# A change to a kernel

A Trainium2 kernel in raw Bass. Each change is traced through the code before it is run; then its result is given, and at the end why.

## The inputs

From the reference program:

~~~python
kernel_name = 'mk_decoder_preln_d1_seqx_r4_e81e9e'
~~~

The reference program's inputs, by name, type and shape:

~~~text
x: float32 [16, 256, 256]
ctx_1024: float32 [16, 256, 256]
L0_attn_W_qkv: float32 [16, 256, 48]
L0_attn_W_out: float32 [16, 16, 256]
L0_xattn_ifgate_w: float32 [16, 768]
L0_xattn_ifgate_b: float32 [16]
L0_xattn_outnorm_w: float32 [256]
L0_ffn_router_w: float32 [256, 8]
L0_ffn_router_b: float32 [8]
L0_ffn_expert_up: float32 [8, 1024, 256]
L0_ffn_expert_down: float32 [8, 256, 1024]
~~~

## The kernel

This version passes the check below. Parts that the changes do not touch are left out, as marked.

~~~python
import numpy as np
import concourse.bass as bass
from concourse import mybir
from contextlib import ExitStack
F32 = mybir.dt.float32
BF = mybir.dt.bfloat16
I32 = mybir.dt.int32
ALU = mybir.AluOpType
ACT = mybir.ActivationFunctionType
AX = mybir.AxisListType
B, S, D = 16, 256, 256
NT = B * 2
NH = 16
MH = 8
E = 8
TOK = B * S
NTILE = 71
REG = TOK + 128
XROWS = E * REG + (NTILE - TOK * 2 // 128) * 128
ROW = 260
NEG = -1.0e30
KF1 = 3
NQ = 3
LAG = 9
EARLY = 16
TBATCH = 9
ONES = float(np.array([0x3F803F80], np.uint32).view(np.float32)[0])
# ... lines 28 to 30 left out
    def __init__(self, sem, keys, step=1):
        self.sem = sem
        self.value = {k: step * (i + 1) for i, k in enumerate(keys)}
    def at(self, *key):
        return self.value.get(key, 0)
class Chain:
    def __init__(self, sem):
        self.sem, self.n = sem, 0
    def up(self):
        self.n += 1
        return 1
class Waits:
    def __init__(self, e):
        self.e, self.have = e, {}
    def wait_ge(self, sem, n):
        if n > self.have.get(id(sem), 0):
            self.have[id(sem)] = n
            self.e.wait_ge(sem, n)
def ok(b):
    return 0 <= b < B
ROUND = {
    "tensor": "AX:1 MG:1 S1:0:0 T0:1:0 PV:2 S1:0:1 QK:-1 T0:1:1 S0:0 VX:0 T2:1 GT:15 weights:1:2 A4:2",
    "vector": "Gp:16 weights:-2:0 A6s:4 weights:-1:1 S1:0:1 S0:0 VX:0 A4:2 weights:1:2 MG:0 AX:0 S1:-1:0 Gs:15 A0s:-3",
    "scalar": "PV:2 A0n:-2 QK:-1 T0:1:1 Gt:13 A6c:4 weights:-2:0 A6n:4 VX:0 T2:1 weights:-1:1 AX:0 GT:15 MG:0 T0:0:0",
    "gpsimd": "weights:0:2 split:0 T0:1:0 T0:1:1 split:0 GT:15 T2:1 A6c:4 A0s:-3 A6s:3",
    "sync": "GT:15 load:0 A4:3 AX:1 Go:16 queries:16 decays:16",
}
LIMITS = {"S1": (0, B - 1), "T0": (0, B - 1), "PV": (0, B - 2), "A0s": (0, B - 1), "A0n": (0, B - 1), "QK": (0, B - 1), "A6s": (0, B - 4),
          "A6n": (0, B - 4), "S0": (0, B - 1), "VX": (0, B), "T2": (0, B - 1), "A6c": (0, B - 4), "A4": (0, B - 2), "AX": (-2, B), "MG": (0, B)}
def words(line):
    for word in line.split():
        kind, lag, *u = word.split(":")
        yield kind, int(lag), int(u[0]) if u else 0
def attn_steps(engine):
    parts = 0
    for i in range(-4, B + 3):
        for kind, lag, u in words(ROUND[engine]):
            b = i - lag
            if kind == "load":
                if ok(b):
                    yield kind, 2 * b, 0
                    yield kind, 2 * b + 1, 0
            elif kind == "split":
                if ok(b):
                    yield kind, parts, 0
                    parts += 1
            elif kind not in LIMITS:
                if b == 0:
                    yield kind, u, 0
            elif LIMITS[kind][0] <= b <= LIMITS[kind][1]:
                yield kind, b, u
    yield "GE", 0, 0
    yield "PV", B - 1, 0
    yield "MG", B + 1, 0
    yield "A4", B - 1, 0
    yield "contexts", 0, 0
    yield "decays", 1, 0
    yield "queries", 1, 0
    yield "contexts", 1, 0
def attention_rest():
    z = B - 1
    return {(0, 0): (("A6s", z - 2), ("Mm", z), ("X1", z - 1), ("A6n", z - 2), ("A6c", z - 2)),
            (0, 1): (("A6s", z - 1), ("XQ", z - 2), ("A6n", z - 1), ("A6c", z - 1)), (0, 2): (("X1", z), ("A6s", z)),
            (1, 0): (("GA", z - 2), ("A6n", z)), (1, 1): (("XQ", z - 1), ("A6c", z)), (2, 0): (("XQ", z),), (2, 1): (("GA", z - 1),),
            (3, 0): (("GA", z), ("Gt", 1)), (3, 1): (("GT", 1),), (3, 2): (("Gs", 1),), (4, 2): (("GE", 1),), (5, 0): (("Gp", 1),),
            (5, 1): (("Go", 1),)}
def weight_chunks():
    loads, splits, pend, chunk = {}, {}, [], 32
    for i in range(B):
        new = range(chunk, chunk + (3 if i == B - 1 else 1 if i == 2 else 2))
        chunk = new.stop
        loads[i] = [c for c in new if c > 33]
        pend += new
        for u in range(3):
            if (u != 1 and (i, u) != (0, 0) or i == B - 1) and pend:
                splits.setdefault(i, []).append(pend.pop(0))
    return loads, splits
ORDER = {
    "tensor": "D:0:0 B6:4 R4:5 PV:1:1 S:0:0 rest:0:0 D:0:1 PV:1:2 rest:0:1 D:0:2 B5:3 S:0:1 PV:0:0 rest:0:2 B4:1 S:0:2",
    "vector": "B4x:2 rest:0:0 S:0:0 R5:5 R6:5 rest:0:1 B5s:2 S:0:1 rest:0:2 R2:4 B4:1 first:14 R3:4 S:0:2 R1:3",
    "scalar": "rest:0:2 split:0 B4p:2 D:0:0 B5n:3 split:0 rest:0:0 D:0:1 rest:0:1 split:0 R1:4 B3:1 B5:3 D:0:2",
    "gpsimd": "B4p:2 rest:0:0 sc:0 R6:5 split:0 split:0 sc:0 rest:0:1 sc:0 split:0 rest:0:2 B5s:2",
    "sync": "load:0 rest:0:2 B1:0:1 B1:-1:0 rest:0:0 B4o:2 rest:0:1 row:15",
}
def mlstm_steps(engine):
    z, a = B - 1, B - 2
    rest, (loads, splits) = attention_rest(), weight_chunks()
    done, ready, sent, part = set(), 0, 0, 0
    for i in range(B):
        for kind, lag, u in words(ORDER[engine]):
            b = i - lag
            if kind == "rest":
                for k, n in rest.get((i, u), ()):
                    yield k, n, 0
            elif kind == "load":
                for c in loads[i]:
                    yield kind, c, 0
            elif kind == "split":
                if splits[i]:
                    yield kind, splits[i].pop(0), 0
            elif kind == "sc":
                for _ in range(2):
                    if sent < ready:
                        yield kind, sent, 0
                        sent += 1
            elif kind in ("first", "row"):
                for j in range((8 if kind == "row" else 1) if b == 0 else 0):
                    yield kind, j, 0
            elif kind == "B1":
                if 1 < b < B:
                    yield kind, b, u
            elif ok(b) and (kind[0] != "R" or b % 2):
                done.add((kind, b, u))
                yield kind, b, u
# ... lines 145 to 154 left out
    for kind, n, *u in [*last, *tail]:
# ... lines 156 to 160 left out
        for _ in range(n):
            yield "moe", part - 1, 0
            part += 1
            if engine == "gpsimd" and part % 2 and sent < ready:
                yield "sc", sent, 0
                sent += 1
    assert engine != "gpsimd" or sent == ready == 64
def of(steps, kind):
    return [s[1:] for s in steps if s[0] == kind]
def build(nc, x, ctx_in, ctx_t, wqkv, wout, wg, bg, gain, wr, br, wup, wdn, cst, out):
    xs = nc.dram_tensor("xs_scr", (XROWS, ROW), F32, kind="Internal").ap()
    osc = nc.dram_tensor("o_scr", (B, D * S), F32, kind="Internal").ap()
    qsc = nc.dram_tensor("q_scr", (B, 128, 2048), BF, kind="Internal").ap()
    gsc = nc.dram_tensor("g_scr", (9, 128, 256), BF, kind="Internal").ap()
    st = ExitStack()
    with st:
        def sb(name, shape, dt, c=st):
            return c.enter_context(nc.sbuf_tensor(name, shape, dt))
        def sem(name):
            return st.enter_context(nc.semaphore(name))
        def sig(name, keys, step=1):
            return Signal(sem(name), keys, step)
        pairs = [st.enter_context(nc.psum_tensor(f"pair{i}", [128, 2, 512], F32)) for i in range(4)]
        banks = [pairs[i // 2][:, i % 2, :] for i in range(8)]
        XB = sb("XB", [128, NT, ROW], F32)
        WU = sb("WU", [128, E * 4096], BF)
        CF = sb("CF", [128, C_END], F32)
# ... lines 188 to 194 left out
        WR = sb("WR", [128, 2, 8], F32)
        BG = sb("BG", [128, 24], F32)
        EM = sb("EM", [128, 2, 128], F32)
        GN = sb("GN", [128, 2], F32)
        dsel = sb("dsel", [128, 2, 32], F32)
        stat = sb("stat", [128, 2, 2, 6], F32)
        LS = sb("LS", [128, 4, 2, 5], F32)
        STG = sb("STG", [128, 2, 512], F32)
# ... lines 203 to 206 left out
        def xb(b):
            return XB[:, 2 * b:2 * b + 2, 0:256]
        TEe = sb("TEe", [128, EARLY], F32)
        TEie = sb("TEie", [128, EARLY], I32)
        RBe = sb("RBe", [128, EARLY], F32)
        RBie = sb("RBie", [128, EARLY], I32)
        t8ie = sb("t8ie", [128, E], I32)
        PMe = sb("PMe", [128, E], F32)
# ... lines 215 to 217 left out
        K = sb("K", [128, NQ, 2, 2, 256], F32, ca)
        Q = sb("Q", [128, NQ, 2, 256], F32, ca)
        Mp = sb("Mp", [128, 2, 2, 4, 32], BF, ca)
        MT = sb("MT", [128, 2, 256], BF, ca)
# ... lines 222 to 228 left out
        On = sb("On", [128, 2, NH, 16], F32, ca)
        Mm = sb("Mm", [128, 2, 2, 256], F32, ca)
        QN = sb("QN", [128, 2, 256], F32, ca)
        CnT = sb("CnT", [128, 2, 256], F32, ca)
        SPL = sb("SPL", [128, 2, 2048], BF, ca)
        Gq = sb("Gq", [128, 512], F32, ca)
        G = Gq[:, :].rearrange("p (k t c) -> p k t c", k=2, t=2)
# ... lines 236 to 239 left out
        MM = sb("MM", [64, 256], F32, ca)
# ... lines 241 to 244 left out
        PT = sb("PT", [128, 4, 2048], F32, ca)
        WQf = PT[:, 0, 0:1536].rearrange("p (k c) -> p k c", k=2)
        WO = OTs[:, 0:2, :]
# ... lines 248 to 251 left out
        LR = sb("LR", [128, 2, 3, 2, 256], BF, cl)
        CX = sb("CX", [128, 2, 2, 256], F32, cl)
        Q1 = sb("Q1", [128, 3072], BF, cl)
        cl.close()
        NX, NY, NF = 8, 3, NTILE - EARLY
# ... lines 257 to 261 left out
        TE = sb("TE", [128, NF], F32)
        TEi = sb("TEi", [128, NF], I32)
        RBi = sb("RBi", [128, NF], I32)
        RB = sb("RB", [128, NF], F32)
# ... lines 266 to 270 left out
        WD = sb("WD", [128, E * 4096], BF)
        WDO = [*range(5), *range(8, 32), *range(5, 8)]
        QS = (WD[:, 5120:8192], Q1[:, :])
        QB = [q[:, 0:2048].rearrange("p (a h k c) -> p a h k c", a=2, h=2, k=2) for q in QS]
        QC = [q[:, 2048:3072].rearrange("p (h k c) -> p h k c", h=2, k=2) for q in QS]
        cb = ExitStack()
        OB = sb("OB", [128, 512], F32)
# ... lines 278 to 283 left out
        SD = sb("SD", [128, 3, 4, 256], F32, cb)
        cb.close()
        XS = XB[:, 0:NX, :]
# ... lines 287 to 293 left out
        XPARTS = ((0, 2), (2, 4), (4, 16), (16, 32))
        def x_lane(b):
            return l_x[next(i for i, (t0, t1) in enumerate(XPARTS) if t0 <= 2 * b < t1)]
# ... lines 297 to 301 left out
        def chunk(c):
            dst, src, width = (WU, wup, 128) if c < 32 else (WD, wdn, 256)
            k = c if c < 32 else WDO[c - 32]
            v = dst[:, 1024 * k:1024 * k + 1024].rearrange("p (a h w) -> p a h w", h=2, w=width)
            return src[:, 512 * k:512 * k + 512], v[:, :, 0, :], v[:, :, 1, :], STG[:, c % 2, :].rearrange("p (a w) -> p a w", w=width)
        lns = [s[:2] for s in dve_attn + dve_steps if s[0] in ("A0s", "A6s", "B5s")]
        LNK = {k: i % 4 for i, k in enumerate(lns)}
        ln_four_before = dict(zip(lns[4:], lns))
# ... lines 310 to 330 left out
        for kind, b, P in pe_attn:
            if kind in ("S1", "T0"):
                users += [(kind, b, P, u) for u in range(2)]
            elif kind in ("S0", "T2"):
                users += [(kind, b, u) for u in range(2)]
            elif kind in ("QK", "VX", "PV", "A4", "AX", "MG", "GT", "GE") or (kind, b) == ("weights", 2):
                users.append((kind, b))
        place = {u: i for i, u in enumerate(users)}
        def pair_of(*user):
            return pairs[place[user] % 4]
        def pair_free(w, *user):
            if place[user] >= 4:
                released(w, *users[place[user] - 4])
        def pair_left(w, k):
            released(w, *[u for i, u in enumerate(users) if i % 4 == k][-1])
        def released(w, kind, b, *u):
# ... lines 347 to 368 left out
            elif kind == "MG":
                w.wait_ge(mt_.sem, mt_.at(b))
                w.wait_ge(ga_.sem, ga_.at(b - 5))
            elif kind == "GT":
                w.wait_ge(g_act.sem, g_act.at("exp", b))
            elif kind == "GE":
                w.wait_ge(g_dve.sem, g_dve.at("em", b))
        def spl(b):
            return SPL[:, b % 2, :].rearrange("p (s h k c) -> p s h k c", s=2, h=2, k=2)
        def blk(n):
            return PT[:, n % 4, :]
        def high(t):
            return t.bitcast(BF).rearrange("p (c h) -> p c h", h=2)[:, :, 1]
# ... lines 382 to 388 left out
        UN = {u: i for i, u in enumerate(us)}
# ... lines 390 to 396 left out
        t_eb, t_ci, t_rb, l_ze = sem("t_eb"), sem("t_ci"), sem("t_rb"), sem("l_ze")
        tiles = [(j,) for j in range(NTILE)]
        halves = [(j, k) for j in range(NTILE) for k in range(2)]
        l_xs = [sem(f"l_xs{k}") for k in range(NX)]
        l_y = [sem(f"l_y{k}") for k in range(NY)]
        fT, fxh, fxl, fw, fdn, fy1, fy = (sig(n, tiles) for n in ("fT", "fxh", "fxl", "fw", "fdn", "fy1", "fy"))
        upm, gel, hhi, hlo = (sig(n, halves) for n in ("upm", "gel", "hhi", "hlo"))
        xtb, yb = banks[0], (banks[1], banks[4])
        parts = 8 * NTILE + LAG
        within = len(of(pe_steps, "moe")) - 1
        def upb(j, k):
            return banks[2 + k] if j < EARLY or j % 2 == 0 else banks[5 + k]
        def upb_before(j):
            return j - 1 if j <= EARLY else j - 2
        def table(first, last, j):
            return first[:, j:j + 1] if j < EARLY else last[:, j - EARLY:j - EARLY + 1]
        def xs_at(j):
            return 16 * (j // NX + 1)
        def y_at(j):
            return 16 * (j // NY + 1)
        ZS, ZD = pairs[0], pairs[1]
# ... lines 418 to 420 left out
        ISQ = float(1.0 / (32.0 ** 0.5))
        ISQ32 = float(1.0 / 32.0)
        EPS = 5e-5
        tb_users = [s[:2] for s in pe_steps if s[0] in ("X1", "XQ", "GA", "GT", "GE", "B4", "B5")]
        def tb_free(w, kind, b):
            i = tb_users.index((kind, b))
# ... lines 427 to 429 left out
            kind, b = tb_users[i - 1]
            if kind == "X1":
                w.wait_ge(x1_.sem, x1_.at(b))
            elif kind == "XQ":
                w.wait_ge(qnl.sem, qnl.at(b))
            elif kind == "GA":
                w.wait_ge(ga_.sem, ga_.at(b))
            elif kind == "GT":
                w.wait_ge(g_act.sem, g_act.at("exp", b))
            elif kind == "GE":
                w.wait_ge(g_dve.sem, g_dve.at("em", b))
            elif kind == "B4":
# ... lines 442 to 446 left out
        def small_read(kind, b):
            return {"B4": ("B4", b), "B6": ("R1", b + 1 - b % 2), "R4": ("R5", b)}[kind]
        def small_free(w, kind, b):
            own = small_reads.index(small_read(kind, b))
            for user in small_users[:small_users.index((kind, b))]:
                k, m = small_read(*user)
                if small_reads.index((k, m)) < own:
                    if k == "B4":
                        w.wait_ge(ms_.sem, ms_.at(m))
                    elif k == "R1":
                        w.wait_ge(rd1.sem, rd1.at(m))
                    else:
                        w.wait_ge(rd5.sem, rd5.at(m))
        def gate_rows(q):
            return slice(64 * q, 64 * q + 64)
        def lgp(b):
            c = 32 + 32 * (b // 2 % 2)
            return banks[7][:, c:c + 32]
        RV = CF[:, C_MASK + 64:C_MASK + 64 + 224].rearrange("p (k t c) -> p k t c", k=7, c=8)
        LG, PR, EQ, KY, O1, O2, TOT = (RV[:, k] for k in range(7))
        WV = WGf[:, :, :].rearrange("p a c -> p (a c)")
        MX, SM, KM, W2 = (WV[:, 32 + 4 * k:36 + 4 * k] for k in range(4))
        SS = WV[:, 48:56].rearrange("p (k t) -> p k t", k=2)
        CNT = WV[:, 56:64]
        MB = WV[:, 80:96].bitcast(BF)
        SLI = WV[:, 96:112].bitcast(I32).rearrange("p (r k t) -> p r k t", r=2, k=2)
        ek = CF[:, C_EK:C_EK + 8].rearrange("p (a c) -> p a c", a=1).broadcast_to([128, 4, E])
        def bt(v):
            return v.rearrange("p (t a) -> p t a", a=1).broadcast_to([128, 4, E])
        def tensor_attn(e, w):
            for kind, b, P in pe_attn:
                if kind == "weights" and b == 2:
                    pair_free(w, kind, b)
                    ps = pair_of(kind, b)
# ... lines 481 to 484 left out
                elif kind in ("S1", "S0"):
# ... lines 486 to 498 left out
                    for g in range(n):
                        a, par = (P, g) if kind == "S1" else (g // 2, g % 2)
                        q0 = 128 if kind == "S1" else 0
                        for j in range(4):
                            rows = slice(32 * j, 32 * j + 32)
                            t = e.matmul(out_[j // 2][:, j % 2, wd * g:wd * g + wd], high(Q[rows, r, a, q0:q0 + 128]),
                                         high(K[rows, r, par, a, 0:wd]), start=False, stop=g == n - 1, skip_group_check=True)
                            if g == n - 1 and j % 2:
                                t.then_inc((s1m if kind == "S1" else s0m).sem, 1)
                elif kind in ("T0", "T2"):
# ... lines 509 to 517 left out
                    for g in range(n):
# ... lines 519 to 524 left out
                        for j in range(4):
                            rows = slice(32 * j, 32 * j + 32)
                            o = out_[j // 2][:, j % 2, wd * g:wd * g + wd]
                            t = e.matmul(o, sel[rows, par, :], MT[rows, a, 256 - wd:256], start=False, stop=True, skip_group_check=True)
                            if g == n - 1 and j % 2:
                                t.then_inc((t0m if kind == "T0" else t2m).sem, 1)
                elif kind == "PV":
# ... lines 532 to 563 left out
                elif kind == "VX":
# ... lines 565 to 576 left out
                    if ok(b - 3):
                        m = b - 3
                        w.wait_ge(l_m[m % 2], 16 * (m // 2 + 1))
                        for dk in range(2):
                            for tt in range(2):
                                t = e.transpose(ps[:, 1, 256 * tt + 128 * dk:256 * tt + 128 * dk + 128], Mm[:, m % 2, dk, 128 * tt:128 * tt + 128], idf)
                        t.then_inc(mT.sem, 1)
                elif kind == "A4":
# ... lines 585 to 607 left out
                elif kind == "MG":
# ... lines 609 to 619 left out
                    if ok(b - 5):
                        tensor_gate_sums(e, w, b - 5, ps[:, 1, 0:32])
                elif kind == "GT":
                    pair_free(w, "GT", b)
                    tensor_gates(e, w, "GT", b, pair_of("GT", b)[:, 0, :])
                elif kind == "GE":
                    pair_free(w, "GE", b)
                    tensor_gates(e, w, "GE", b, pair_of("GE", b)[:, 0, :])
        def tensor_gates(e, w, kind, q, ps):
            if kind == "GT":
                w.wait_ge(g_act.sem, g_act.at("tanh", q))
                for k in range(2):
                    for tt in range(2):
                        t = e.transpose(ps[0:64, 256 * k + 128 * tt:256 * k + 128 * tt + 128], G[:, k, tt, gate_rows(q)], idf)
            else:
                w.wait_ge(g_act.sem, g_act.at("em", q))
                for tt in range(2):
                    t = e.transpose(ps[:, 64 * tt:64 * tt + 64], cs_[:, 128 * tt:128 * tt + 128], idf[0:64, 0:64])
            t.then_inc(g_pe.sem, 1)
# ... lines 639 to 652 left out
        def heads(u):
            if u < 2:
                return ((u, 0, 0, 0, 256),)
            return ((0, 1, 0, 128, 128), (1, 1, 128, 128, 128))
        def tensor_mlstm(e, w, experts):
            for kind, b, u in pe_steps:
# ... lines 659 to 697 left out
                elif kind == "PV":
# ... lines 699 to 706 left out
                    for dk, st_, z0, t0, wd in heads(u):
                        for j in range(4):
                            e.matmul(ob[32 * j:32 * j + 32, 256 * dk + t0:256 * dk + 256], CX[:, r, st_, 128 * dk + 32 * j:128 * dk + 32 * j + 32],
                                     SD[:, un % 3, j, z0:z0 + wd], start=u == 0, stop=u == 2 and dk == 1, skip_group_check=True)
                    for dk, st_, z0, t0, wd in heads(u):
                        for j in range(4):
                            t = e.matmul(den[32 * j:32 * j + 32, t0:256], dsel[:, dk, :], SD[:, un % 3, j, z0:z0 + wd],
                                         start=u == 0, stop=u == 2 and dk == 1, skip_group_check=True)
                    t.then_inc(pvb.sem, 1)
                elif kind == "B4":
# ... lines 717 to 742 left out
                        c = 8 * (2 * r + tt)
                        for dk in range(2):
                            t = e.matmul(lgp(b)[:, c:c + 8], x3T[:, dk, 128 * tt:128 * tt + 128], WR[:, dk, :], start=dk == 0, stop=dk == 1)
                    t.then_inc(lg_.sem, 1)
                elif kind == "R4":
                    w.wait_ge(mb_.sem, mb_.at(b))
                    small_free(w, kind, b)
                    e.matmul(cnt[:, 0:32], Ub[:, :], MB, start=True, stop=False, skip_group_check=True)
                    for k in range(1, 4):
                        e.matmul(cnt[:, 8 * k:32], onesb[:, :], MB[:, 0:32 - 8 * k], start=False, stop=k == 3, skip_group_check=True)
                    for k in range(4):
                        t = e.matmul(cnt[:, 32:40], onesb[:, :], MB[:, 8 * k:8 * k + 8], start=k == 0, stop=k == 3)
                    t.then_inc(rmm.sem, 1)
                elif kind == "X1":
                    tb_free(w, kind, b)
                    w.wait_ge(l_m[b % 2], 16 * (b // 2 + 1))
                    for dk in range(2):
                        for tt in range(2):
                            t = e.transpose(tb[:, 256 * tt + 128 * dk:256 * tt + 128 * dk + 128], Mm[:, b % 2, dk, 128 * tt:128 * tt + 128], idf)
                    t.then_inc(mT.sem, 1)
                elif kind == "XQ":
                    tb_free(w, kind, b)
                    w.wait_ge(qn_.sem, qn_.at(b))
                    for tt in range(2):
                        for dk in range(2):
                            t = e.transpose(tb[:, 256 * dk + 128 * tt:256 * dk + 128 * tt + 128], QN[:, tt, 128 * dk:128 * dk + 128], idf)
                    t.then_inc(qT.sem, 1)
                elif kind == "GA":
                    tb_free(w, kind, b)
                    tensor_gate_sums(e, w, b, tb[:, 0:32])
                elif kind in ("GT", "GE"):
                    tb_free(w, kind, b)
                    tensor_gates(e, w, kind, b, tb)
                elif kind == "moe":
                    experts(b)
        def tensor_moe(e, w):
            def transposes(j):
                w.wait_ge(l_xs[j % NX], xs_at(j))
                w.wait_ge(fxl.sem, fxl.at(j - 1))
                for dk in range(2):
                    t = e.transpose(xtb[:, 256 * (j % 2) + 128 * dk:256 * (j % 2) + 128 * dk + 128], XS[:, j % NX, 128 * dk:128 * dk + 128], idf)
                t.then_inc(fT.sem, 1)
            reg = {}
            hands = [e.alloc_register(f"te{k}") for k in range(16)]
            def load8(j):
                if j % 8:
                    return {}
                w.wait_ge(t_eb if j < EARLY else t_rb, 1)
                n = min(8, NTILE - j)
                own = hands[j % 16:j % 16 + n]
                e.reg_load(own, TEie[0:1, j:j + n] if j < EARLY else TEi[0:1, j - EARLY:j - EARLY + n])
                return {j + k: e.snap(own[k], min_val=0, max_val=7) for k in range(n)}
            def part(g):
                if g < 0:
                    w.wait_ge(sd_.sem, sd_.at(B - 1, 2))
                    transposes(0)
                    w.wait_ge(w_lo, 64)
                    return
                j, fm = divmod(g, 8)
                if j < NTILE:
                    r = j % 2
                    if fm == 0:
                        w.wait_ge(fxl.sem, fxl.at(j))
                        reg.update(load8(j))
                    k = fm // 4
                    if fm % 4 == 0:
                        w.wait_ge(gel.sem, gel.at(upb_before(j), k))
                    n = 0
                    for dk in range(2):
                        for hw, hx in ((0, 0), (0, 1), (1, 0)):
                            off = 512 * fm + 256 * dk + 128 * hw
                            t = e.matmul(upb(j, k)[:, 128 * (fm % 4):128 * (fm % 4) + 128], WU[:, bass.ds(reg[j] * 4096 + off, 128)],
                                         XTs[:, r, hx, dk, :], start=n == 0, stop=n == 5)
                            n += 1
                    if fm % 4 == 3:
                        t.then_inc(upm.sem, 1)
                if g >= LAG:
                    i, fk = divmod(g - LAG, 8)
                    r = i % 2
                    w.wait_ge(hlo.sem, hlo.at(i, fk // 4))
                    if fk == 0:
                        w.wait_ge(ob_.sem, ob_.at(B - 1))
                        w.wait_ge(fy.sem, fy.at(i - 2))
                        w.wait_ge(fy1.sem, fy1.at(i - 2))
                    hsl = slice(128 * fk, 128 * fk + 128)
                    e.matmul(yb[r][:, 0:512], Hh[:, r, hsl], WD[:, bass.ds(reg[i] * 4096 + 512 * fk, 512)], start=fk == 0, stop=False,
                             skip_group_check=True)
                    t = e.matmul(yb[r][:, 0:256], Hl[:, r, hsl], WD[:, bass.ds(reg[i] * 4096 + 512 * fk, 256)], start=False, stop=fk == 7,
                                 skip_group_check=True)
                    if fk == 7:
                        t.then_inc(fdn.sem, 1)
                if fm == KF1 and j + 1 < NTILE:
                    transposes(j + 1)
            return part
        def ln_stats(e, w, kind, b):
            k = LNK[kind, b]
            mv = LS[:, k, :, :]
            src = xb(b)
            if (kind, b) in ln_four_before:
                old, m = ln_four_before[kind, b]
                done = {"A0s": xn_, "A6s": qn_, "B5s": x3_}[old]
                w.wait_ge(done.sem, done.at(m))
            for tt in range(2):
                e.bn_stats(stat[:, k % 2, tt, 0:6], src[:, tt, :]).then_inc(dvc.sem, dvc.up())
            w.wait_ge(dvc.sem, dvc.n)
            for tt in range(2):
                e.bn_aggr(mv[:, tt, 0:2], stat[:, k % 2, tt, 0:6]).then_inc(dvc.sem, dvc.up())
            w.wait_ge(dvc.sem, dvc.n)
            e.tensor_tensor(mv[:, :, 2], mv[:, :, 1], CF[:, C_EP:C_EP + 1].broadcast_to([128, 2]), ALU.add).then_inc(var.sem, 1)
        def vector_setup(e, w):
            w.wait_ge(l_c, 16)
            e.tensor_copy(idb[:, :], idf)
            e.tensor_copy(mkb[:, :], CF[:, C_MASK:C_MASK + 128])
            e.tensor_copy(sel[:, :, :], CF[:, C_S0:C_S0 + 2].rearrange("p (a c) -> p a c", c=1).broadcast_to([128, 2, 128]))
            e.tensor_copy(Ub[:, :], CF[:, C_U:C_U + 128]).then_inc(cbf, 1)
        QKV = (slice(0, 512), slice(512, 768))
        def vector_weights(e, w, part):
            if part < 2:
                w.wait_ge(wqh, part + 1)
                e.tensor_tensor(WQl[:, :, QKV[part]], WQf[:, :, QKV[part]], WQh[:, :, QKV[part]], ALU.subtract).then_inc(wql, 1)
                return
            w.wait_ge(l_wg, 80)
# ... lines 865 to 878 left out
        def vector_attn(e, w):
            for kind, b, P in dve_attn:
                if kind == "weights":
                    vector_weights(e, w, b)
                elif kind == "A0s":
                    w.wait_ge(x_lane(b), 16)
                    ln_stats(e, w, kind, b)
                elif kind == "A6s":
                    w.wait_ge(x1_.sem, x1_.at(b))
                    ln_stats(e, w, kind, b)
# ... lines 889 to 895 left out
                elif kind == "S0":
                    for u in range(2):
                        w.wait_ge(s0m.sem, s0m.at(b, u))
                        e.tensor_reduce(Mph[:, 0, :, 2 * u:2 * u + 2, :].rearrange("p a j r -> p j a r"),
                                        pair_of("S0", b, u)[:, :, :].rearrange("p j (a r c) -> p j a r c", a=2, r=2),
                                        AX.X, ALU.max, negate=True).then_inc(mx0.sem, 1)
                elif kind == "VX" and ok(b - 3):
                    m = b - 3
                    w.wait_ge(mT.sem, mT.at(m))
# ... lines 905 to 916 left out
                elif kind == "AX":
# ... lines 918 to 923 left out
                    if ok(b + 2):
                        m = b + 2
                        w.wait_ge(xh_.sem, xh_.at(m))
                        e.tensor_tensor(xTl[:, m % 2, :, :], ps[:, 0, :].rearrange("p (k c) -> p k c", k=2), xTh[:, m % 2, :, :],
                                        ALU.subtract).then_inc(xl_.sem, 1)
                elif kind == "MG" and ok(b - 5):
                    vector_gate_sums(e, w, b - 5, pair_of("MG", b)[:, 1, 0:32])
                elif kind == "Gs":
                    vector_gate_scans(e, w, b)
                elif kind == "GE":
                    vector_gate_ends(e, w, b, pair_of("GE", b)[:, 0, :])
                elif kind == "Gp":
                    vector_gate_parts(e, w, b)
        def vector_gate_sums(e, w, m, ps):
            w.wait_ge(gate.sem, gate.at(m))
            e.tensor_tensor(G[:, :, :, 8 * m:8 * m + 8], ps.rearrange("p (t k h) -> p k t h", t=2, k=2),
                            BG[:, 0:16].rearrange("p (k a h) -> p k a h", k=2, a=1).broadcast_to([128, 2, 2, 8]), ALU.add).then_inc(ga_.sem, 1)
# ... lines 941 to 953 left out
        def vector_gate_ends(e, w, q, ps):
            w.wait_ge(g_pe.sem, g_pe.at("emT", q))
            e.tensor_scalar(EM[:, :, gate_rows(q)], ps[:, 0:128].rearrange("p (t c) -> p t c", t=2), 0.0, None, ALU.add).then_inc(g_dve.sem, 1)
        def vector_gate_parts(e, w, q):
# ... lines 958 to 962 left out
            for n in range(3):
                for k, src in enumerate((gg_, MM)):
                    v = src[:, :] if n == 0 else rest[k]
                    t = e.tensor_copy(pp[:, 3 * k + n, :], v)
                    t.then_inc(g_dve.sem if n == 2 and k else dvc.sem, 1 if n == 2 and k else dvc.up())
                w.wait_ge(dvc.sem, dvc.n)
                for k, src in enumerate((gg_, MM)):
# ... lines 970 to 973 left out
        def vector_mlstm(e, w, experts):
            def link(t):
                t.then_inc(dvc.sem, dvc.up())
                w.wait_ge(dvc.sem, dvc.n)
# ... lines 978 to 982 left out
            for kind, b, u in dve_steps:
                r = b % 2
                t0 = 2 * b - 2
                if kind == "S":
# ... lines 987 to 989 left out
                    e.tensor_tensor(SD[:, un % 3, :, :], ZS[:, :, :].rearrange("p g (a c) -> p (g a) c", a=2), SD[:, un % 3, :, :], ALU.mult).then_inc(sd_.sem, 1)
                elif kind == "A6s":
                    w.wait_ge(x1_.sem, x1_.at(b))
                    ln_stats(e, w, kind, b)
                elif kind == "X1":
                    w.wait_ge(mT.sem, mT.at(b))
                    e.tensor_tensor(xb(b), tb[:, :].rearrange("p (t c) -> p t c", t=2), xb(b), ALU.add).then_inc(x1_.sem, 1)
                elif kind == "XQ":
                    w.wait_ge(qnh.sem, qnh.at(b))
                    e.tensor_tensor(spl(b)[:, 0, 1, :, :], tb[:, :].rearrange("p (k c) -> p k c", k=2), spl(b)[:, 0, 0, :, :],
                                    ALU.subtract).then_inc(qnl.sem, 1)
                elif kind == "GA":
                    vector_gate_sums(e, w, b, tb[:, 0:32])
                elif kind == "Gs":
                    vector_gate_scans(e, w, b)
                elif kind == "GE":
                    vector_gate_ends(e, w, b, tb)
                elif kind == "Gp":
                    vector_gate_parts(e, w, b)
                elif kind == "moe":
# ... lines 1010 to 1074 left out
        def over(v, n):
            return v.rearrange("p (a c) -> p a c", a=1).broadcast_to([128, n, E])
        def tile_nos(j, n):
            return CF[:, C_J + j:C_J + j + n].rearrange("p (j a) -> p j a", a=1).broadcast_to([128, n, E])
        def vector_first(e, w, link):
# ... lines 1080 to 1085 left out
            e.tensor_scalar(a8[:, 3, :], a8[:, 1, :], -128.0, float(REG), ALU.mult, ALU.add)
            link(e.tensor_scalar(PMe[:, :], a8[:, 2, :], float(EARLY), None, ALU.min))
            for j in range(0, EARLY, 8):
                link(e.tensor_tensor(a88, over(a8[:, 2, :], 8), tile_nos(j, 8), ALU.is_le))
                link(e.tensor_reduce(TEe[:, j:j + 8], a88, AX.X, ALU.add))
                link(e.tensor_tensor(a88, a88, over(a8[:, 3, :], 8), ALU.mult))
                link(e.tensor_reduce(RBe[:, j:j + 8], a88, AX.X, ALU.add))
            e.tensor_scalar(TEe[:, :], TEe[:, :], 7.0, None, ALU.min)
            link(e.scalar_tensor_tensor(RBe[:, :], CF[:, C_J:C_J + EARLY], 128.0, RBe[:, :], ALU.mult, ALU.add))
            e.tensor_copy(TEie[:, :], TEe[:, :])
            e.tensor_copy(RBie[:, :], RBe[:, :]).then_inc(t_eb, 1)
# ... lines 1097 to 1121 left out
        def vector_moe(e, w):
            def low(j):
                r = j % 2
                w.wait_ge(fxh.sem, fxh.at(j))
                e.tensor_tensor(XTs[:, r, 1, :, :], xtb[:, 256 * r:256 * r + 256].rearrange("p (k c) -> p k c", k=2), XTs[:, r, 0, :, :],
                                ALU.subtract).then_inc(fxl.sem, 1)
            def part(g):
                if g < 0:
                    low(0)
                    return
                j, fm = divmod(g, 8)
                if j < NTILE and fm % 4 == 3:
                    r, k = j % 2, fm // 4
                    hs = slice(512 * k, 512 * k + 512)
                    w.wait_ge(gel.sem, gel.at(j, k))
# ... lines 1137 to 1139 left out
                    e.tensor_tensor(Hl[:, r, hs], Hf[:, r, hs], Hh[:, r, hs], ALU.subtract).then_inc(hlo.sem, 1)
                if g >= LAG and (g - LAG) % 8 == 7:
                    i = (g - LAG) // 8
                    r = i % 2
# ... lines 1144 to 1146 left out
                    e.scalar_tensor_tensor(Yf[:, i % NY, :], yb[r][:, 0:256], ix[:, i % NX, 1:2], yt[:, r, :], ALU.mult, ALU.add).then_inc(fy.sem, 1)
                if fm == KF1 and j + 1 < NTILE:
                    low(j + 1)
            return part
        def scaled(e, k, src, dst):
            for tt in range(2):
                t = e.activation(dst[:, tt, :], src[:, tt, :], ACT.Identity, bias=LS[:, k, tt, 4:5], scale=LS[:, k, tt, 3:4])
            return t
        def scalar_attn(e, w):
            for kind, b, P in act_attn:
                if kind == "weights" and b < 2:
                    w.wait_ge(l_w[b], 16)
                    e.activation(WQh[:, :, QKV[b]], WQf[:, :, QKV[b]], ACT.Copy).then_inc(wqh, 1)
                elif kind == "A0n":
                    w.wait_ge(rstd.sem, rstd.at("A0s", b))
                    w.wait_ge(xT.sem, xT.at(b - 1))
                    scaled(e, LNK["A0s", b], xb(b), xn).then_inc(xn_.sem, 1)
                elif kind == "A6n":
                    scalar_norm2(e, w, b)
                elif kind == "T0":
# ... lines 1167 to 1183 left out
                elif kind == "QK":
# ... lines 1185 to 1190 left out
                    e.activation(K[:, r, 1, :, :], ps[:, 1, :].rearrange("p (a c) -> p a c", a=2), ACT.Copy, scale=m1).then_inc(ko_.sem, 1)
                elif kind == "VX" and ok(b):
                    w.wait_ge(vmm.sem, vmm.at(b))
                    w.wait_ge(p_init.sem, p_init.at("V1"))
                    w.wait_ge(pv.sem, pv.at(b - 2))
                    e.activation(Vv[:, b % 2, :, :, 0:16], pair_of("VX", b)[:, 0, :].rearrange("p (t n h) -> p t n h", t=2, h=16),
                                 ACT.Copy).then_inc(v_.sem, 1)
                elif kind == "A6c":
                    scalar_context(e, w, b)
                elif kind == "AX":
# ... lines 1201 to 1203 left out
                    if ok(b + 2):
# ... lines 1205 to 1207 left out
                        e.activation(xTh[:, m % 2, :, :], ps[:, 0, :].rearrange("p (k c) -> p k c", k=2), ACT.Copy).then_inc(xh_.sem, 1)
                elif kind == "MG" and ok(b):
                    w.wait_ge(mpT.sem, mpT.at(b))
                    w.wait_ge(t2m.sem, t2m.at(b - 1, 1))
# ... lines 1212 to 1229 left out
        def scalar_context(e, w, b):
            w.wait_ge(l_cx, 16 * (b + 1))
            w.wait_ge(l_sp[b % 2], 16 * (b // 2))
            w.wait_ge(gate.sem, gate.at(b - 2))
            e.activation(spl(b)[:, 1, 0, :, :], CnT[:, :, :], ACT.Copy).then_inc(ch_.sem, 1)
        def scalar_norm2(e, w, b):
            w.wait_ge(rstd.sem, rstd.at("A6s", b))
            w.wait_ge(qT.sem, qT.at(b - 1))
            scaled(e, LNK["A6s", b], xb(b), QN).then_inc(qn_.sem, 1)
        def scalar_queries(e, w, m, ps):
            w.wait_ge(qT.sem, qT.at(m))
            w.wait_ge(l_sp[m % 2], 16 * (m // 2))
            w.wait_ge(gate.sem, gate.at(m - 2))
            e.activation(spl(m)[:, 0, 0, :, :], ps.rearrange("p (k c) -> p k c", k=2), ACT.Copy).then_inc(qnh.sem, 1)
# ... lines 1244 to 1297 left out
            def high(j):
                r = j % 2
                w.wait_ge(fT.sem, fT.at(j))
                w.wait_ge(upm.sem, upm.at(j - 2, 1))
                e.activation(XTs[:, r, 0, :, :], xtb[:, 256 * r:256 * r + 256].rearrange("p (k c) -> p k c", k=2), ACT.Copy).then_inc(fxh.sem, 1)
# ... lines 1303 to 1323 left out
        def rstds(e, w, kind, b):
            mv = LS[:, LNK[kind, b], :, :]
            w.wait_ge(var.sem, var.at(kind, b))
            w.wait_ge(p_init.sem, p_init.at("half"))
            e.tensor_tensor(mv[:, :, 3], mv[:, :, 2], mhalf[:, 0:2], ALU.pow).then_inc(poc.sem, poc.up())
            w.wait_ge(poc.sem, poc.n)
            for tt in range(2):
                t = e.tensor_scalar(mv[:, tt, 4:5], mv[:, tt, 0:1], mv[:, tt, 3:4], -1.0, ALU.mult, ALU.mult)
            t.then_inc(rstd.sem, 1)
        def pool_split(e, w, c):
            _, hi, lo, s = chunk(c)
            w.wait_ge(l_st[c % 2], 16 * (c // 2 + 1))
            e.tensor_copy(hi, s).then_inc(poc.sem, poc.up())
            w.wait_ge(poc.sem, poc.n)
            e.tensor_tensor(lo, s, hi, ALU.subtract).then_inc(w_lo, 1)
# ... lines 1339 to 1349 left out
            def causal(v, n, done):
                dg = v.rearrange("p (g c) -> p g c", g=n)[:, :, 0:128]
                e.affine_select(out=dg, in_=dg, pattern=[[0, n], [1, 128]], compare_op=ALU.is_ge, fill=0.0, base=0,
                                channel_multiplier=-1).then_inc(done.sem, 1)
# ... lines 1354 to 1378 left out
        def pool_context(e, w, b):
            w.wait_ge(ch_.sem, ch_.at(b))
            e.tensor_tensor(spl(b)[:, 1, 1, :, :], CnT[:, :, :], spl(b)[:, 1, 0, :, :], ALU.subtract).then_inc(cl_.sem, 1)
# ... lines 1382 to 1415 left out
        def gpsimd_moe(e, w):
            def weights(j):
                q = j % NX
                w.wait_ge(t_eb if j < EARLY else t_rb, 1)
                w.wait_ge(l_xs[q], xs_at(j))
                w.wait_ge(fT.sem, fT.at(min(j, 1)))
                w.wait_ge(fy.sem, fy.at(j - NX))
                e.tensor_scalar(ix[:, q, 0:1], XS[:, q, 259:260], table(TEe, TE, j), XS[:, q, 258:259], ALU.is_equal, ALU.mult).then_inc(poc.sem, poc.up())
                w.wait_ge(poc.sem, poc.n)
                e.tensor_tensor(ix[:, q, 1:2], ix[:, q, 0:1], XS[:, q, 257:258], ALU.add).then_inc(fw.sem, 1)
# ... lines 1426 to 1441 left out
        def load_chunk(e, w, c):
            src, _, _, _ = chunk(c)
            if c >= 2:
                w.wait_ge(w_lo, c - 1)
            e.dma_start(STG[:, c % 2, :], src).then_inc(l_st[c % 2], 16)
        def contexts_t(e, w, b):
            w.wait_ge(ch_.sem, ch_.at(b - 1))
            w.wait_ge(cl_.sem, cl_.at(b - 1))
            e.dma_start(CnT[:, :, :], ctx_t[b]).then_inc(l_cx, 16)
        def queries_out(e, w, m):
            w.wait_ge(cl_.sem, cl_.at(m))
            w.wait_ge(qnl.sem, qnl.at(m))
            e.dma_start(qsc[m], SPL[:, m % 2, :]).then_inc(l_sp[m % 2], 16)
        def sync_attn(e, w):
            def load_x(i):
                t0, t1 = XPARTS[i]
                e.dma_start(XB[:, t0:t1, 0:256], xv[:, t0:t1, :]).then_inc(l_x[i], 16)
# ... lines 1459 to 1504 left out
        def merged(e, w, b):
            w.wait_ge(l_o, 32 * (b + 1))
            w.wait_ge(mT.sem, mT.at(b - 2))
            e.dma_start(Mm[:, b % 2, :, :], osc[b, :].rearrange("(k p s) -> p k s", p=128, s=256)).then_inc(l_m[b % 2], 16)
        def gates_out(e, w, q):
            w.wait_ge(g_dve.sem, g_dve.at("pp", q))
            for k in range(2):
                e.dma_start(gsc[6 * k:6 * k + 3, gate_rows(q), :].rearrange("k p c -> p k c"), pp[:, 3 * k:3 * k + 3, :]).then_inc(l_g, 16)
        def contexts(e, w, b):
            w.wait_ge(t2m.sem, t2m.at(B - 1, 1))
            w.wait_ge(pvb.sem, pvb.at(b - 2, 2))
            e.dma_start(CX[:, b % 2, :, :], ctx_in[b].rearrange("(t p) d -> p t d", p=128)).then_inc(l_cb[b % 2], 16)
        def queries(e, w, b):
            r = b % 2
            w.wait_ge(s_.sem, s_.at(b - 2, 2))
            w.wait_ge(qb_z, min(b, 1) + 1)
            w.wait_ge(l_sp[r], 16 * (b // 2 + 1))
            e.dma_start(QC[r].rearrange("p h k c -> p (h k c)"), qsc[b, :, 1024:2048]).then_inc(l_q[r], 16)
            for j in range(4):
                e.dma_start(QB[r][32 * j:32 * j + 32, j % 2, :, :, :].rearrange("p h k c -> p (h k c)"),
                            qsc[b, 32 * j:32 * j + 32, 0:1024]).then_inc(l_q[r], 16)
        def decays(e, w, b):
            r = b % 2
            w.wait_ge(d_.sem, d_.at(b - 2, 2))
            w.wait_ge(lr_z, 1)
            w.wait_ge(l_on, 48)
            w.wait_ge(l_g, 32 * (b // 8 + 1))
            for j in range(4):
                hv = gsc[:, 8 * b:8 * b + 8, :].rearrange("q (k j) c -> q k j c", j=4)[:, :, j, :]
                e.dma_start(LR[32 * j:32 * j + 6, r, 0, :, :], hv[0:6]).then_inc(l_lr[r], 16)
                e.dma_start(LR[32 * j:32 * j + 6, r, 1 + j % 2, :, :], hv[3:9]).then_inc(l_lr[r], 16)
# ... lines 1536 to 1573 left out
        def tile_rows(e, w, j):
            w.wait_ge(t_eb if j < EARLY else t_rb, 1)
            if j >= NX:
                w.wait_ge(l_y[(j - NX) % NY], y_at(j - NX))
            src = RBie[0:1, j:j + 1] if j < EARLY else RBi[0:1, j - EARLY:j - EARLY + 1]
            row = e.value_load(src, min_val=0, max_val=XROWS - 128)
            e.dma_start(XS[:, j % NX, :], xs[bass.ds(row, 128), :]).then_inc(l_xs[j % NX], 16)
        def sync_moe(e, w):
            for j in range(EARLY, NTILE):
                tile_rows(e, w, j)
            for j in range(NTILE - NY, NTILE):
                w.wait_ge(l_y[j % NY], y_at(j))
        with nc.Block() as block:
            @block.sync
            def _(e):
                w = Waits(e)
                sync_attn(e, w)
                sync_mlstm(e, w)
                sync_moe(e, w)
            @block.gpsimd
            def _(e):
                w = Waits(e)
                gpsimd_attn(e, w)
                experts = gpsimd_moe(e, w)
                gpsimd_mlstm(e, w, experts)
                for g in range(within, parts):
                    experts(g)
                for j in range(NTILE - NY, NTILE):
                    w.wait_ge(l_y[j % NY], y_at(j))
            @block.scalar
            def _(e):
                w = Waits(e)
                scalar_attn(e, w)
                experts = scalar_moe(e, w)
                scalar_mlstm(e, w, experts)
                for g in range(within, parts):
                    experts(g)
            @block.vector
            def _(e):
                w = Waits(e)
                vector_setup(e, w)
                vector_attn(e, w)
                experts = vector_moe(e, w)
                vector_mlstm(e, w, experts)
                for g in range(within, parts):
                    experts(g)
            @block.tensor
            def _(e):
                w = Waits(e)
                tensor_attn(e, w)
                experts = tensor_moe(e, w)
                tensor_mlstm(e, w, experts)
                for g in range(within, parts):
                    experts(g)
_INS = ["x", "ctx", "ctxt", "wqkv", "wout", "wg", "bg", "gain", "wr", "br", "wup", "wdn", "cst"]
# ... lines 1629 to 1668 left out
def kernel(**inputs):
    import concourse.bacc as _bacc
    from concourse import mybir as _mybir
    from concourse.bass_utils import run_bass_kernel_spmd as _run
    arrays = layout(inputs)
    nc = _bacc.Bacc("TRN2", target_bir_lowering=False, num_devices=1)
    args = [nc.dram_tensor(n + "_in", arrays[n].shape, F32, kind="ExternalInput").ap() for n in _INS]
    out = nc.dram_tensor("out_d", (TOK + 128, D), F32, kind="ExternalOutput").ap()
    build(nc, *args, out)
    r = _run(nc, [{n + "_in": arrays[n] for n in _INS}], core_ids=[0])
    return r.results[0]["out_d"][:TOK].reshape(B, S, D)
~~~

## The check

Each version is built for the chip and then run in the instruction-level simulator with its race detector on. The run must end, and the outputs must be finite and agree with the reference within bounds. A version can fail by a data race, a semaphore race, a deadlock, NaN or inf, wrong values, a read of memory that it has not written, or a refusal by the build. The simulator fills memory that was never written with NaN and refuses most reads of bytes that still belong to an earlier tile.

## Change 1, to the kernel above

~~~diff
--- before.py
+++ after.py
@@ -89,11 +89,10 @@
     yield "contexts", 1, 0
 def attention_rest():
     z = B - 1
-    return {(0, 0): (("A6s", z - 2), ("Mm", z), ("X1", z - 1), ("A6n", z - 2), ("A6c", z - 2)),
-            (0, 1): (("A6s", z - 1), ("XQ", z - 2), ("A6n", z - 1), ("A6c", z - 1)), (0, 2): (("X1", z), ("A6s", z)),
-            (1, 0): (("GA", z - 2), ("A6n", z)), (1, 1): (("XQ", z - 1), ("A6c", z)), (2, 0): (("XQ", z),), (2, 1): (("GA", z - 1),),
-            (3, 0): (("GA", z), ("Gt", 1)), (3, 1): (("GT", 1),), (3, 2): (("Gs", 1),), (4, 2): (("GE", 1),), (5, 0): (("Gp", 1),),
-            (5, 1): (("Go", 1),)}
+    return {(0, 0): (("A6s", z - 2), ("Mm", z), ("A6n", z - 2), ("A6c", z - 2)), (0, 1): (("X1", z - 1), ("XQ", z - 2)),
+            (0, 2): (("A6s", z - 1), ("A6n", z - 1), ("A6c", z - 1)), (1, 0): (("GA", z - 2),), (1, 1): (("X1", z), ("XQ", z - 1), ("A6s", z)),
+            (1, 2): (("A6n", z), ("A6c", z)), (2, 0): (("GA", z - 1),), (2, 1): (("XQ", z),), (3, 0): (("GA", z),), (3, 1): (("Gt", 1),),
+            (3, 2): (("GT", 1),), (4, 1): (("Gs", 1),), (5, 0): (("GE", 1),), (5, 1): (("Gp", 1),), (6, 0): (("Go", 1),)}
 def weight_chunks():
     loads, splits, pend, chunk = {}, {}, [], 32
     for i in range(B):
~~~

### Trace

1. The diff has one hunk, in `attention_rest()`, with z = 15. It moves the leftover attention steps among (round, slot) keys.
   - (0,0) loses X1 14. (0,1) becomes X1 14, XQ 13. (0,2) becomes A6s 14, A6n 14, A6c 14.
   - (1,0) becomes GA 13. (1,1) becomes X1 15, XQ 14, A6s 15. (1,2) becomes A6n 15, A6c 15.
   - GA 14, XQ 15 and GA 15 keep or shift slots within rounds 2 and 3. Gt, GT, Gs, GE, Gp and Go of half 1 move to (3,1), (3,2), (4,1), (5,0), (5,1), (6,0).
   - Touched by order only, among others: XB, QN, SPL, CnT, LS, the tb bank, G, and semaphores x1_, qn_, qT, qnh, qnl, ch_, l_cx, ga_, g_act, g_pe, g_dve. No shape or operand changes.

2. How is a key turned into engine order? `mlstm_steps` walks `words(ORDER[engine])` and for "rest" does `for k, n in rest.get((i, u), ())`. The slot order inside a round is therefore each engine's own:
   - tensor: 0, 1, 2; vector: 0, 1, 2; gpsimd: 0, 1, 2.
   - scalar: "rest:0:2 split:0 ... rest:0:0 D:0:1 rest:0:1", so 2, 0, 1.
   - sync: 2, 0, 1.
   
   Slot 2 of a round comes before slots 0 and 1 of that same round on scalar and sync.

3. Which norms remain for this phase? `LIMITS` gives A6n (0, B - 4), so blocks 0 to 12 are done in attention and 13, 14, 15 come from this table. Scalar is the engine whose ROUND line holds A6n, and `scalar_norm2` is its routine.

4. Scalar order before the change: (0,2) held only X1 and A6s. Then (0,0) gave A6n 13, A6c 13; (0,1) gave XQ 13, A6n 14, A6c 14; round 1 gave A6n 15, then XQ 14, A6c 15. Ascending, with XQ 13 ahead of A6n 14.

5. Scalar order after the change, round 0: (0,2) gives A6n 14, A6c 14; then (0,0) gives A6n 13, A6c 13; then (0,1) gives XQ 13. Block 14 is normalised ahead of block 13.

6. Does A6n 14 need anything from block 13? `w.wait_ge(qT.sem, qT.at(b - 1))` with b = 14 asks for qT of block 13. With ascending keys that is 14, while attention's blocks 0 to 12 supply 13 increments. The increment comes from tensor's XQ 13: `t.then_inc(qT.sem, 1)`, issued behind `w.wait_ge(qn_.sem, qn_.at(b))`. qn_ of block 13 is raised by `scaled(...).then_inc(qn_.sem, 1)` in scalar's A6n 13, which sits behind A6n 14 in the scalar stream. The cycle is scalar A6n 14 → tensor XQ 13 → scalar A6n 13 → scalar A6n 14.

7. Could another key order of the hidden signals open it? If qn_ counted blocks in the scalar's new order, qn_.at(13) would be 15; with ascending keys it is 14. Only 13 norms have completed when scalar stops at its fourteenth, so tensor blocks under either numbering. Could `Waits` drop the wait? It skips only when `n > self.have.get(id(sem), 0)` is false, and no earlier scalar step has cause to wait for qT of 13; the printed ones are `scalar_queries(m)` for earlier m and A6n up to 12, which asks for 11. Nothing printed drops it.

8. If A6n 14 is held earlier by rstd of A6s 14, the stream is stopped all the same. X1 14 and A6s 14 on vector and gpsimd lie in slots 1 and 2, which may or may not be reached; scalar still cannot go past the qT wait.

9. A6c shows the same inversion. `scalar_context(14)` waits `16 * (b + 1)` = 240 on l_cx, meaning fifteen loads. `contexts_t(14)` waits `ch_.at(b - 1)`, raised by scalar's A6c 13, now later. The sync dispatch is left out, but this second loop agrees with the first.

10. The gate steps: Gt 1 in (3,1) and GT 1 in (3,2) make scalar run GT 1 before Gt 1 in round 3. Tensor's GT waits `g_act.at("tanh", q)`. The scalar side, `scalar_gates`, is left out; this looks like a third inversion, never reached.

11. Does the build reject first? Counts of steps and operands are unchanged, and lists such as `tb_users` are derived from the step order. The visible assertion concerns only gpsimd's "sc" count. The Trainium skill's page "Debugging Trainium Hangs" names unsatisfiable semaphore waits as a usual cause of a hang, which fits step 6.

12. Weighing: the A6n 14 / XQ 13 / A6n 13 cycle holds on every schedule, since each link is an in-order stream or an explicit wait, and it arises in round 0 of the second phase. The context and gate inversions rank behind it. The forecast is a deadlock. The left-out `scalar_mlstm` dispatch is the only reservation.

Verdict before the run: it deadlocks (chance of passing: 3 in 100).

### Result

The version deadlocked.

~~~text
DeadlockException: Deadlock detected!
simulate(): machine quiescent with 29 timeline(s) still parked — deadlock:
  core 0 I-12220: parked on SemWait { wait: SyncWait { sync_type: semaphore, id: 185, ant_name: Some("te_"), wait_mode: sem_ge_imm, wait_value: Some(1), wait_reg: None }, receive_overhead_ns: 29 }
  core 0 I-2397: parked on SemWait { wait: SyncWait { sync_type: semaphore, id: 161, ant_name: Some("ch_"), wait_mode: sem_ge_imm, wait_value: Some(14), wait_reg: None }, receive_overhead_ns: 35 }
[cut]
~~~

## Trying a fix

Steps 5, 6 and 9 found this. The cut message's `ch_` wait for 14 fits scalar's A6c 13 stuck behind A6n 14; its owner is unprinted, and the `te_` line is presumably downstream. Repairs must order slots 2, 0, 1 too: also move A6n/A6c 15 and, per step 10, GT.

~~~diff
--- before.py
+++ after.py
@@ -90,8 +90,9 @@
 def attention_rest():
     z = B - 1
-    return {(0, 0): (("A6s", z - 2), ("Mm", z), ("A6n", z - 2), ("A6c", z - 2)), (0, 1): (("X1", z - 1), ("XQ", z - 2)),
-            (0, 2): (("A6s", z - 1), ("A6n", z - 1), ("A6c", z - 1)), (1, 0): (("GA", z - 2),), (1, 1): (("X1", z), ("XQ", z - 1), ("A6s", z)),
-            (1, 2): (("A6n", z), ("A6c", z)), (2, 0): (("GA", z - 1),), (2, 1): (("XQ", z),), (3, 0): (("GA", z),), (3, 1): (("Gt", 1),),
-            (3, 2): (("GT", 1),), (4, 1): (("Gs", 1),), (5, 0): (("GE", 1),), (5, 1): (("Gp", 1),), (6, 0): (("Go", 1),)}
+    return {(0, 0): (("A6s", z - 2), ("Mm", z), ("A6n", z - 2), ("A6c", z - 2)),
+            (0, 1): (("X1", z - 1), ("XQ", z - 2), ("A6s", z - 1), ("A6n", z - 1), ("A6c", z - 1)),
+            (1, 0): (("GA", z - 2),), (1, 1): (("X1", z), ("XQ", z - 1), ("A6s", z), ("A6n", z), ("A6c", z)),
+            (2, 0): (("GA", z - 1),), (2, 1): (("XQ", z),), (3, 0): (("GA", z),), (3, 1): (("Gt", 1), ("GT", 1)),
+            (4, 1): (("Gs", 1),), (5, 0): (("GE", 1),), (5, 1): (("Gp", 1),), (6, 0): (("Go", 1),)}
 def weight_chunks():
     loads, splits, pend, chunk = {}, {}, [], 32
~~~

Scalar now runs A6n 13, XQ 13, A6n 14, XQ 14, A6n 15 and then XQ 15, so each qT wait has its supplier ahead of it, and vector's XQ always precedes the A6s that follows in its slot. Gt precedes GT on every engine. The later X1, Gs, GE, Gp and Go are kept. The remaining risk is a left-out wait, or memory of the first phase reused before the later gate steps finish. A pass is likelier than not. Chance of passing: 77 in 100.

The patched version passed the check.

The run confirms the patched table in the simulator; it was not run on a chip. The patch cures the inversion for blocks 14 and 15. It gives up the separate slots for A6s, A6n and A6c 14, for A6n and A6c 15, and for GT, but keeps the other moves. "Repairs must" move GT rests on the left-out `scalar_gates`, and no run tested that part alone. The `te_` reading is a guess too.

## Why change 1 failed

Each stream issues in order and the waits are explicit, so no step that a wait needs, directly or through another engine's waits, may queue behind it. Before the change slot (0,2) held no scalar step. `scalar_norm2` waits for rstd first: vector's A6s stands behind its XQ, which needs scalar's XQ of the same block, and change 1 queues that step behind the A6n. The order around A6n 15 closes the same way. A chip would hang as well (not run).

The trace in hindsight. The forecast was right, by a true cycle. Step 2 decided it through the slot order 2, 0, 1, and steps 5 and 6 carried it to A6n 14. Step 6 follows the second wait of `scalar_norm2`; the rstd wait stands before it. Step 8 leaves open whether A6s 14 is reached, yet the printed orders settle it: vector's XQ 13 blocks it. Step 9's sync dispatch is left out. Step 10 rests on the left-out `scalar_gates` and stays unproved; the patched version runs Gt 1 and GT 1 in that order in (3,1). Step 7 rests on printed waits alone, and the result shows nothing against it. The trace does not follow A6n 15, whose place in (1,2) closes a like cycle.

To carry over. When steps move between slots of a shared schedule table, expand every engine's own slot order and follow each step's waits (here rstd, qT, qnh, ch_) through the other engines, and check that none leads back to a step queued behind it.
